# A change to a kernel

A Trainium2 kernel in raw Bass. Each change is traced through the code before it is run; then its result is given, and at the end why.

## The inputs

From the reference program:

~~~python
kernel_name = 'mk_decoder_postln_d1_seqx_r8_951b7f'
~~~

The reference program's inputs, by name, type and shape:

~~~text
x: float32 [32, 64, 256]
ctx_512: float32 [32, 64, 64]
L0_attn_Wq: float32 [256, 256]
L0_attn_Wk: float32 [256, 256]
L0_attn_Wv: float32 [256, 256]
L0_attn_Wg: float32 [256, 256]
L0_attn_Wp: float32 [256, 256]
L0_xattn_Wq: float32 [2048, 256]
L0_xattn_w_kc_q: float32 [16, 128, 192]
L0_xattn_w_kc_kv: float32 [16, 128, 64]
L0_xattn_W_qr: float32 [16, 192, 64]
L0_xattn_W_kr: float32 [16, 64, 64]
L0_xattn_Wo: float32 [256, 2048]
L0_ffn_gate_weight: float32 [32, 256]
L0_ffn_gate_up_proj: float32 [32, 192, 256]
L0_ffn_down_proj: float32 [32, 256, 96]
L0_ffn_layer_alpha: float32 []
~~~

## The kernel

This version passes the check below. Parts that the changes do not touch are left out, as marked.

~~~python
from contextlib import ExitStack
import numpy as np
import concourse.bass as bass
from concourse import mybir
F32 = mybir.dt.float32
F32R = mybir.dt.float32r
I32 = mybir.dt.int32
ALU = mybir.AluOpType
ACT = mybir.ActivationFunctionType
AX = mybir.AxisListType.X
P = 128
D = 256
KC = D // P
SEQ = 64
TOKENS = 32 * SEQ
TILES = 4
BT = TILES * P
BLOCKS = TOKENS // BT
SEQS = BT // SEQ
PAIRS = 8
QUADS = PAIRS // 2
SLOTS = 3 * QUADS
DC = 64
DQ = 192
HALF = DQ // 2
EXPERTS = 32
INTER = 96
TOPK = 8
TAU = 0.05
GROUP = 4
ROWS = GROUP * INTER // P
SHARE = INTER // ROWS
GROUPS = EXPERTS // GROUP
GW = GROUP * INTER
LN_EPS = 1e-5
RMS_EPS = float(np.finfo(np.float32).eps)
RSQRT_SEED = 1597463007.0
def build(nc, a, out, c_dram):
    ctx = ExitStack()
    sb = lambda stack, name, shape, dt=F32: stack.enter_context(nc.sbuf_tensor(name, shape, dt))
    sem = lambda name: ctx.enter_context(nc.semaphore(name))
    x2T_all = sb(ctx, "x2T_all", [P, KC, TOKENS])
    c_all = sb(ctx, "c_all", [P, BLOCKS * TILES, EXPERTS])
    ident = sb(ctx, "ident", [P, P])
# ... lines 45 to 63 left out
    u_w = sb(att, "u_w", [P, PAIRS, D])
    roped = sb(att, "roped", [P, 8, BT])
    kv = sb(att, "kv", [P, SEQS, DC])
    kt = sb(att, "kt", [P, SEQS, DC])
    bd = sb(att, "bd", [P, SEQS, P])
    bdT = sb(att, "bdT", [P, SEQS, P])
    prod = sb(att, "prod", [P, 4, BT])
    x1 = sb(att, "x1", [P, TILES, D])
    x2T = sb(att, "x2T", [P, KC, BT])
    gate_w = sb(att, "gate_w", [P, KC, EXPERTS])
    rev_index = sb(att, "rev_index", [P, EXPERTS])
# ... lines 75 to 79 left out
    rs = sb(att, "rs", [P, 8, TILES])
    prod2 = sb(att, "prod2", [P, 2, BT])
    ss = small[:, 0:4]
    nt = small[:, 12:24].rearrange("p (k t) -> p k t", t=4)
# ... lines 84 to 105 left out
    ffn = ExitStack()
    f_raw = sb(ffn, "f_raw", [P, 2, KC * 2 * GW + ROWS * D])
    f_hi = sb(ffn, "f_hi", [P, 2, KC * 2 * GW + ROWS * D], F32R)
    f_lo = sb(ffn, "f_lo", [P, 2, KC * 2 * GW + ROWS * D], F32R)
    cT = sb(ffn, "cT", [P, TOKENS])
    cb = sb(ffn, "cb", [P, 2, TOKENS])
    y_hi = sb(ffn, "y_hi", [P, KC, TOKENS], F32R)
    y_lo = sb(ffn, "y_lo", [P, KC, TOKENS], F32R)
    sg = sb(ffn, "sg", [P, 2, BT])
    su = sb(ffn, "su", [P, 2, BT])
    hc = sb(ffn, "hc", [P, 2, BT])
    h_hi = sb(ffn, "h_hi", [P, 3, BT], F32R)
    h_lo = sb(ffn, "h_lo", [P, 3, BT], F32R)
    res = sb(ffn, "res", [P, BLOCKS, TILES, D])
    fst = sb(ffn, "fst", [P, TILES, 6])
    fsm = sb(ffn, "fsm", [P, 32])
# ... lines 122 to 124 left out
    ffn.close()
    acc = x2T_all
    GU = KC * 2 * GW
    def gate_up(w, kc, gu, j):
        o = (kc * 2 + gu) * GW + j * P
        return w[:, o:o + P]
    def down(w, j, m):
        o = GU + j * D + m * P
        return w[:, o:o + P]
    ps = ctx.enter_context(nc.psum_tensor("ps", [P, 8, 512], F32))
    bank = lambda i: ps[:, i, :]
    KV_BANKS = (3, 5)
    FIRST_KV_BANKS = (4, 5)
    LOGITS = ps[:, 7, 0:TILES * EXPERTS]
    m_bank = lambda g, h: 4 + (g + h) % 2
    lq_bank = lambda b, g, j: 0 if g == QUADS - 1 and j == 1 and b < BLOCKS - 1 else 4 + 2 * j
    score_bank = lambda b: 2 if b < BLOCKS - 1 else 0
    turn_bank = lambda b: 2 - score_bank(b)
    made = lambda i: (prod[:, 0:2], prod[:, 2:4], prod2[:, 0:2])[i % 3]
    a_pair = lambda a, k: a[:, k % KC, k // KC // 2].rearrange("p (r h j c) -> p r h j c", h=2, j=2, c=32)[:, :, :, k // KC % 2]
    a_psum = lambda k: ps[:, k % 4, 0:384].rearrange("p (r h c) -> p r h c", h=2, c=32)
    LAST_LOGITS = ps[:, 4, 0:TILES * EXPERTS]
    s_ident, s_tables = sem("ident_loaded"), sem("tables_loaded")
# ... lines 148 to 180 left out
    s_own_v, s_kprod = sem("vector_own_steps"), sem("kv_products_ready")
# ... lines 182 to 187 left out
    s_g, s_up = sem("gate_in_psum"), sem("up_in_psum")
    s_sg, s_su, s_hc = sem("silu_ready"), sem("silu_up_ready"), sem("hidden_ready")
    s_hhi, s_hlo = sem("hidden_hi_ready"), sem("hidden_lo_ready")
    s_d, s_acc = sem("down_step_done"), sem("accumulated")
    s_res_end = sem("last_tiles_ready")
    s_ft, s_scale, s_res, s_out = sem("ffn_out_in_psum"), sem("final_scale_ready"), sem("result_ready"), sem("result_stored")
    class Own:
        def __init__(self, eng, s):
            self.eng, self.s, self.n = eng, s, 0
        def step(self, ins):
            ins.then_inc(self.s, 1)
            self.n += 1
            return self.n
        def need(self, n=None):
            self.eng.wait_ge(self.s, self.n if n is None else n)
        def restart(self):
            self.need()
            self.eng.sem_clear(self.s)
            self.n = 0
    def split_matmuls(pe, dst, l_hi, l_lo, r_hi, r_lo, first, last, check=False):
        pe.matmul(dst, l_hi, r_hi, start=first, stop=False, skip_group_check=check)
        pe.matmul(dst, l_hi, r_lo, start=False, stop=False, skip_group_check=check)
        return pe.matmul(dst, l_lo, r_hi, start=False, stop=last, skip_group_check=check)
    def rsqrt(dve, own, value, y, t, half):
        own.need()
        own.step(dve.tensor_scalar(y.bitcast(I32), value.bitcast(I32), -0.5, RSQRT_SEED, ALU.mult, ALU.add))
        for _ in range(3):
            own.need()
            own.step(dve.scalar_tensor_tensor(out=t, in0=y, scalar=half, in1=y, op0=ALU.mult, op1=ALU.mult))
            own.need()
            own.step(dve.scalar_tensor_tensor(out=y, in0=t, scalar=1.5, in1=y, op0=ALU.add, op1=ALU.mult))
# ... lines 219 to 233 left out
    STEPS = 2 * BLOCKS * ROWS
    NB = 2 * BLOCKS
    FIRST_ORDER = ((0, 0), (0, 1), (0, 2), (1, 0), (1, 1), (0, 3), (1, 2), (1, 3))
    LAST_ORDER = ((0, 0), (0, 1), (0, 2), (1, 0), (1, 1), (1, 2), (0, 3), (1, 3))
    def turn_of(nb, first, last=False):
        return FIRST_ORDER[nb] if first else LAST_ORDER[nb] if last else (nb // BLOCKS % 2, nb % BLOCKS)
    def place(k, first, last=False):
        return (*turn_of(k // ROWS, first, last), k % ROWS)
    cols = lambda n: slice(n * BT, (n + 1) * BT)
    def over_groups(eng, body):
        body(0, True, False)
        with eng.Fori(0, GROUPS // 2 - 2) as i:
            body(i + 1, False, False)
        body(GROUPS // 2 - 1, False, True)
    C_BANKS = (2, 3, 6, 4)
    def turn_c(pe, n):
        if n == LAST:
            pe.wait_ge(s_c, BLOCKS)
        else:
            pe.wait_ge(s_kept, 32 * LAST + 1)
        for t in range(TILES):
            src = rt[:, 3, t, :] if n == LAST else c_all[:, TILES * n + t, :]
            mm = pe.transpose(ps[0:EXPERTS, C_BANKS[n], t * P:(t + 1) * P], src, ident[:])
        mm.then_inc(s_ctp, 1)
    def cT_out(act, n):
        act.wait_ge(s_q, 24 * BLOCKS)
        act.wait_ge(s_ctp, n + 1)
        act.activation(cT[0:EXPERTS, cols(n)], ps[0:EXPERTS, C_BANKS[n], :], ACT.Copy).then_inc(s_cT, 1)
    def y_hi_out(act, n):
        src = x2T[:] if n == LAST else x2T_all[:, :, cols(n)]
        if n == LAST:
            act.wait_ge(s_x2T, 4 * BLOCKS)
        else:
            act.wait_ge(s_q, 24 * BLOCKS)
            act.wait_ge(s_kept, 32 * LAST + 1)
        act.activation(y_hi[:, :, cols(n)], src, ACT.Copy).then_inc(s_yhi, 1)
    def y_lo_out(pool, n):
        src = x2T[:] if n == LAST else x2T_all[:, :, cols(n)]
        pool.wait_ge(s_yhi, n + 1)
        for m in range(KC):
            ins = pool.tensor_tensor(y_lo[:, m, cols(n)], src[:, m], y_hi[:, m, cols(n)].bitcast(F32), ALU.subtract)
        ins.then_inc(s_ylo, 1)
    def f_hi_out(act, w, part):
        s = slice(part * 768, (part + 1) * 768)
        act.activation(f_hi[:, w, s], f_raw[:, w, s], ACT.Copy).then_inc(s_fhi, 1)
    F_PARTS = 6
    f_hi_step = lambda w, first, last: (20 if first else 14) if w == 0 else 2 if last else 4
    f_lo_step = lambda w, last: 15 if w == 0 else 3 if last else 5
    def f_lo_part(eng, w, g, part):
        eng.wait_ge(s_fhi, g * 3 + part // 2 + 1)
        s = slice(part * 384, (part + 1) * 384)
        ins = eng.tensor_tensor(f_lo[:, w, s], f_raw[:, w, s], f_hi[:, w, s].bitcast(F32), ALU.subtract)
        if part == F_PARTS - 1:
            ins.then_inc(s_flo, 1)
    def h_lo_out(eng, done, k, used=True):
        eng.wait_ge(s_hhi, done + 1)
        if used:
            eng.wait_ge(s_d, done - 2)
        if eng is nc.gpsimd and k == POOL_STEPS[0]:
            eng.wait_ge(s_hlo, done)
        eng.tensor_tensor(h_lo[:, k % 3], hc[:, k % 2], h_hi[:, k % 3].bitcast(F32), ALU.subtract).then_inc(s_hlo, 1)
    X2_STEPS, LOGITS_STEP, ROUTE_STEPS, TURN_C = (2, 4), 5, (8, 8, 9, 9, 10, 10), 11
    NORM2_STEP = 1
    FINAL_BANKS = (4, 4, 4, 0)
    POOL_STEPS = range(14, 22)
    TURN_OUT_STEPS, STATS_STEPS, SCALE_STEPS, APPLY_STEPS = (15, 18, 21), (15, 18, 22), (16, 19, 23), (17, 20)
    def final_sum(n):
        f = FINAL_BANKS[n]
        return ps[:, f:f + 2, :].rearrange("p k (t d) -> p (k t) d", d=D)
    def ffn_scalar(act, x2T_out):
        def body(it, first, last):
            base = it * STEPS
            def hi(k):
                act.wait_ge(s_hc, base + k + 1)
                if not first or k >= 3:
                    act.wait_ge(s_d, base + k - 2)
                act.activation(h_hi[:, k % 3], hc[:, k % 2], ACT.Copy).then_inc(s_hhi, 1)
            for k in range(STEPS):
                act.wait_ge(s_g, base + k + 1)
                if not first or k >= 2:
                    act.wait_ge(s_su, base + k - 1)
                act.activation(sg[:, k % 2], bank(2 * (k % 2)), ACT.Silu).then_inc(s_sg, 1)
                if not first or k >= 1:
                    hi(k - 1)
                if first and k in X2_STEPS:
                    for i in range(2):
                        x2T_out(LAST, 2 * X2_STEPS.index(k) + i, 4 + i)
# ... lines 321 to 328 left out
                if 0 <= part < 3:
                    if part == 0:
                        act.wait_ge(s_fload[1], it * 32 + 32)
                    f_hi_out(act, 1, part)
                part = k - f_hi_step(0, first, last)
                if 0 <= part < 3 and not last:
                    if part == 0:
                        act.wait_ge(s_fload[0], it * 32 + 64)
                        act.wait_ge(s_d, base + (6 if first else 4) * ROWS)
                    f_hi_out(act, 0, part)
                if last and k in APPLY_STEPS:
                    final_apply(APPLY_STEPS.index(k))
            if last:
                hi(STEPS - 1)
                final_apply(2)
                final_apply(3)
        def final_apply(n):
            y = final_sum(n)
            act.wait_ge(s_scale, n + 1)
            for t in range(2 if n == LAST else TILES):
                act.activation(res[:, n, t], y[:, t], ACT.Identity, bias=fscale[:, n, 1, t:t + 1],
                               scale=fscale[:, n, 0, t:t + 1]).then_inc(s_res, 1)
        over_groups(act, body)
    def ffn_pool(pool):
        for part in range(F_PARTS):
            f_lo_part(pool, 1, 1, part)
        y_lo_out(pool, LAST)
        for part in range(F_PARTS):
            f_lo_part(pool, 0, 2, part)
        for k in POOL_STEPS:
            h_lo_out(pool, (GROUPS // 2 - 1) * STEPS + k, k)
    def ffn_sync(sp, keep_x2):
        def load(w, g):
            sp.dma_start(f_raw[:, w, 0:GU], a["L0_ffn_gate_up_proj"][g]).then_inc(s_fload[w], 16)
            sp.dma_start(f_raw[:, w, GU:], a["L0_ffn_down_proj"][g]).then_inc(s_fload[w], 16)
        def load_c(w, g, n):
            rows = c_dram[g, :, cols(n)].unsqueeze(1).broadcast_to((GROUP, SHARE, BT))
            sp.dma_start(cb[:, w, cols(n)], rows).then_inc(s_cb[w][n], 16)
        def store_c(n):
            sp.wait_ge(s_cT, n + 1)
            sp.dma_start(c_dram.rearrange("g e t -> (g e) t")[:, cols(n)], cT[0:EXPERTS, cols(n)]).then_inc(s_cdram, 16)
            sp.wait_ge(s_cdram, 16 * n + 16)
            load_c(0, 0, n)
            load_c(1, 1, n)
        sp.wait_ge(s_qr, SLOTS * BLOCKS)
        sp.wait_ge(s_q, 24 * BLOCKS)
        sp.wait_ge(s_kept, 32 * LAST + 1)
        load(0, 0)
        for n in range(LAST):
            store_c(n)
        sp.wait_ge(s_sub, 8 * LAST + 4)
        load(1, 1)
        keep_x2(LAST)
        store_c(LAST)
        with sp.Fori(0, GROUPS // 2 - 1) as it:
            for w in range(2):
                sp.wait_ge(s_flo, 2 * it + w + 1)
                load(w, 2 * it + w + 2)
            for w in range(2):
                for n in range(BLOCKS):
                    sp.wait_ge(s_hc, it * STEPS + ROWS * max(BLOCKS * w + n + 1, FIRST_ORDER.index((w, n)) + 1))
                    load_c(w, 2 * it + w + 2, n)
        for n in range(BLOCKS):
            if n == LAST:
                sp.wait_ge(s_res_end, 2)
                sp.dma_start(out[n, :, 2:4], res[:, n, 2:4]).then_inc(s_out, 16)
                sp.wait_ge(s_res, TILES * n + 2)
                sp.dma_start(out[n, :, 0:2], res[:, n, 0:2]).then_inc(s_out, 16)
            else:
                sp.wait_ge(s_res, TILES * (n + 1))
                sp.dma_start(out[n], res[:, n]).then_inc(s_out, 16)
        sp.wait_ge(s_out, 16 * (BLOCKS + 1))
    def ffn_vector(dve, own, residual2, norm2, shift_logits, route):
        dve.sem_inc(s_acc, 1)
        def final_norm(n, part):
            y = final_sum(n)
            own.need()
            if part == 0:
                for t in range(TILES):
                    dve.wait_ge(s_ft, n + 1 + (n == LAST and t >= 2))
                    own.step(dve.bn_stats(fst[:, t, :], y[:, t]))
            else:
                for t in range(TILES):
                    own.step(dve.bn_aggr(fmv[:, t, :], fst[:, t, :]))
                own.need()
                own.step(dve.tensor_scalar(fnt[:, 0], fmv[:, :, 1], LN_EPS, None, ALU.add))
                own.step(dve.tensor_scalar(fnt[:, 1], fmv[:, :, 1], LN_EPS, -0.5, ALU.add, ALU.mult))
                rsqrt4(dve, own, fnt[:, 0], fscale[:, n, 0], fnt[:, 2], fnt[:, 3], fnt[:, 1])
                own.need()
                dve.scalar_tensor_tensor(out=fscale[:, n, 1], in0=fmv[:, :, 0], scalar=-1.0, in1=fscale[:, n, 0],
                                         op0=ALU.mult, op1=ALU.mult).then_inc(s_scale, 1)
                dve.wait_ge(s_scale, n + 1)
        def body(it, first, last):
            base = it * STEPS
            def lo(k):
                h_lo_out(dve, base + k, k, not first or k >= 3)
            def accumulate(nb):
                w, n = turn_of(nb, first, last)
                if first and w == 0 and n == LAST:
                    dve.wait_ge(s_kept, 32 * LAST + 17)
                dve.wait_ge(s_d, base + ROWS * (nb + 1))
                dve.wait_ge(s_acc, it * NB + nb + 1)
                halves = 2 if last and nb == NB - 1 else 1
                for i in range(halves):
                    s = slice(i * BT // halves, (i + 1) * BT // halves)
                    a = acc[:, :, n * BT + s.start:n * BT + s.stop]
                    dve.tensor_tensor(a, a, ps[:, 6:8, s], ALU.add).then_inc(s_acc, 1)
            for k in range(STEPS):
                w, n, j = place(k, first, last)
                dve.wait_ge(s_sg, base + k + 1)
                dve.wait_ge(s_up, base + k + 1)
                dve.tensor_tensor(su[:, k % 2], sg[:, k % 2], bank(2 * (k % 2) + 1), ALU.mult).then_inc(s_su, 1)
                if j == 0:
                    dve.wait_ge(s_cb[w][n], it * 16 + 16)
                if last and k - 2 in POOL_STEPS:
                    dve.wait_ge(s_hlo, base + k - 1)
                dve.wait_ge(s_su, base + k + 1)
                dve.tensor_tensor(hc[:, k % 2], su[:, k % 2], cb[:, w, cols(n)], ALU.mult).then_inc(s_hc, 1)
                if (k - 4) % ROWS == 0 and (not first or k >= 4):
                    accumulate((k - 4) // ROWS)
                if last and k == POOL_STEPS[-1] + 2:
                    dve.wait_ge(s_hlo, base + k - 1)
                if (not first or k >= 1) and not (last and k - 1 in POOL_STEPS):
                    lo(k - 1)
                for w, g in ((1, 2 * it + 1), (0, 2 * it + 2)):
                    part = k - f_lo_step(w, last)
                    if 0 <= part < F_PARTS and not first and not (last and w == 0):
                        f_lo_part(dve, w, g, part)
                if first and k == 0:
                    residual2(LAST, 3, 6)
                if first and k in (NORM2_STEP, NORM2_STEP + 1):
                    norm2(LAST, 2 + k - NORM2_STEP)
                if first and k == LOGITS_STEP + 1:
                    shift_logits(LAST, LAST_LOGITS)
                for part in range(6):
                    if first and k == ROUTE_STEPS[part]:
                        route(LAST, part)
                if last and k in STATS_STEPS:
                    final_norm(STATS_STEPS.index(k), 0)
                if last and k in SCALE_STEPS[0:2]:
                    final_norm(SCALE_STEPS.index(k), 1)
            if last:
                lo(STEPS - 1)
                final_norm(2, 1)
                accumulate(NB - 1)
                final_norm(3, 0)
                final_norm(3, 1)
                y = final_sum(LAST)
                for t in (2, 3):
                    dve.tensor_scalar(res[:, LAST, t], y[:, t], fmv[:, t, 0:1], fscale[:, LAST, 0, t:t + 1],
                                      ALU.subtract, ALU.mult).then_inc(s_res_end, 1)
        over_groups(dve, body)
    def ffn_up(pe, it, k, first, last=False):
        base = it * STEPS
        w, n, j = place(k, first, last)
        f = 2 * (k % 2)
        if j == 0 and n == 0:
            pe.wait_ge(s_fhi, 3 * (2 * it + w) + 3)
            pe.wait_ge(s_flo, 2 * it + w + 1)
        if first and j == 0 and w == 0:
            pe.wait_ge(s_ylo, n + 1)
        if first and k == 0:
            pe.wait_ge(s_sub, 8 * BLOCKS)
        if first and k == 1:
            pe.wait_ge(s_at, 4 * BLOCKS)
        if not first or k >= 2:
            pe.wait_ge(s_su, base + k - 1)
        for gu, s in ((0, s_g), (1, s_up)):
            for kc in range(KC):
                mm = split_matmuls(pe, bank(f + gu), gate_up(f_hi[:, w], kc, gu, j), gate_up(f_lo[:, w], kc, gu, j),
                                   y_hi[:, kc, cols(n)], y_lo[:, kc, cols(n)], kc == 0, kc == KC - 1)
            mm.then_inc(s, 1)
    def ffn_tensor(pe, turn_x2, logits):
        def body(it, first, last):
            base = it * STEPS
            def dn(k):
                w, n, j = place(k, first, last)
                pe.wait_ge(s_hlo, base + k + 1)
                if first and k == 0:
                    pe.wait_ge(s_r2, 4 * BLOCKS)
                if j == 0:
                    pe.wait_ge(s_acc, it * NB + k // ROWS + 1)
                for m in range(KC):
                    mm = split_matmuls(pe, bank(6 + m), down(f_hi[:, w], j, m), down(f_lo[:, w], j, m),
                                       h_hi[:, k % 3], h_lo[:, k % 3], j == 0, j == ROWS - 1)
                mm.then_inc(s_d, 1)
            def turn_out(n):
                pe.wait_ge(s_acc, it * NB + LAST_ORDER.index((1, n)) + 2)
                if n in (1, 2):
                    pe.wait_ge(s_res, TILES * n)
                if n == LAST:
                    pe.wait_ge(s_su, base + STEPS - 1)
                f = FINAL_BANKS[n]
                for t in range(TILES):
                    if n == LAST and t == 2:
                        pe.wait_ge(s_acc, it * NB + NB + 2)
                    for m in range(KC):
                        c = n * BT + t * P
                        mm = pe.transpose(ps[:, f + t // 2, (t % 2) * D + m * P:(t % 2) * D + (m + 1) * P],
                                          acc[:, m, c:c + P], ident[:])
                    if t == TILES - 1 or n == LAST and t == 1:
                        mm.then_inc(s_ft, 1)
            for k in range(STEPS):
                if not first or k >= 2:
                    ffn_up(pe, it, k, first, last)
                    dn(k - 2)
                if first and k in X2_STEPS:
                    pe.wait_ge(s_ct, 8 * BLOCKS)
                    pe.wait_ge(s_x2T, 4 * LAST + 2 * X2_STEPS.index(k))
                    for i in range(2):
                        turn_x2(LAST, 2 * X2_STEPS.index(k) + i, 4 + i)
                if first and k == LOGITS_STEP:
                    logits(LAST, LAST_LOGITS)
                if first and k == TURN_C:
                    turn_c(pe, LAST)
                if last and k in TURN_OUT_STEPS:
                    turn_out(TURN_OUT_STEPS.index(k))
            if last:
                dn(STEPS - 2)
                dn(STEPS - 1)
                turn_out(3)
        over_groups(pe, body)
    block = ctx.enter_context(nc.Block())
    LAST = BLOCKS - 1
    def over_blocks(linear, pairs, cross):
        linear(0)
        pairs(0, False, True)
        for b in range(LAST):
            cross(b, True)
            pairs(b + 1, True, b + 1 < LAST)
        cross(LAST, False)
    @block.sync
    def _(sp):
        def load_x(b):
            sp.dma_start(xb[:], a["x"][b]).then_inc(s_xb, 16)
        def load_kv(b):
            for h in range(2):
                sp.dma_start(kv[64 * h:64 * h + 64, :, :], a["ctx_512"][b]).then_inc(s_kv, 16)
        load_x(0)
        sp.dma_start(ident[:], a["ident"]).then_inc(s_ident, 16)
        for i, name in enumerate(("L0_attn_Wq", "L0_attn_Wk", "L0_attn_Wv", "L0_attn_Wg")):
            sp.dma_start(raw_w[i], a[name]).then_inc(s_raw0[i], 16)
# ... lines 571 to 584 left out
        def keep_x2(b):
            sp.wait_ge(s_x2T, 4 * b + 4)
            sp.dma_start(x2T_all[:, :, bass.ts(b, BT)], x2T[:]).then_inc(s_kept, 16)
        def keep_c(b):
            sp.wait_ge(s_c, b + 1)
            sp.dma_start(c_all[:, bass.ts(b, TILES), :], rt[:, 3, :, :]).then_inc(s_kept, 16)
        def next_kv(b):
            sp.wait_ge(s_bd, 2 * b + 2)
            load_kv(b + 1)
        def next_x(b):
            sp.wait_ge(s_r1, 2 * b + 2)
            load_x(b + 1)
# ... lines 597 to 607 left out
    def _(pool):
# ... lines 609 to 612 left out
        def rope_kv(b):
            pool.wait_ge(s_kv, 32 * b + 32)
            for lo, src in ((0, 32), (32, 0)):
                sink = ropek[:, 1, lo:lo + 32].unsqueeze(1).broadcast_to((P, SEQS, 32))
                pool.tensor_tensor(kt[:, :, lo:lo + 32], kv[:, :, src:src + 32], sink, ALU.mult).then_inc(s_kprod, 1)
            pool.wait_ge(s_kprod, 3 * b + 2)
            pool.tensor_tensor(kv[:], kv[:], cosk, ALU.mult).then_inc(s_kprod, 1)
        def sum_kv(b):
            pool.wait_ge(s_kprod, 3 * b + 3)
            pool.tensor_tensor(kt[:], kv[:], kt[:], ALU.add).then_inc(s_kvr, 1)
        def diagonal(b):
            pool.wait_ge(s_kprod, 3 * b + 3)
            for h in range(2):
                r = slice(64 * h, 64 * h + 64)
                if h:
                    pool.wait_ge(s_bd, 2 * b + 1)
                pool.tensor_tensor(bd[r, :, 64 * h:64 * h + 64], kv[r], kt[r], ALU.add).then_inc(s_bd, 1)
            pool.wait_ge(s_bd, 2 * b + 2)
        def linear(b):
            rope_kv(b)
            diagonal(b)
        def pairs(b, later, following):
            if later:
                pool.wait_ge(s_uo, 4 * b)
            for t in range(SLOTS):
                for k in range(2):
                    pool.wait_ge(s_rp, 24 * b + 2 * t + k + 1)
                    if t >= 4 and k == 0:
                        pool.wait_ge(s_qr, SLOTS * b + t - 3)
                    pool.tensor_tensor(roped[:, 2 * (t % 4) + k], made(2 * t + k)[:, 0], made(2 * t + k)[:, 1], ALU.add)\
                        .then_inc(s_rope, 1)
        def cross(b, following):
            if following:
                if b:
                    pool.wait_ge(s_c, b)
                rope_kv(b + 1)
                pool.wait_ge(s_nrm, 8 * b + 2)
                sum_kv(b + 1)
            else:
                for n in range(LAST):
                    y_lo_out(pool, n)
                    for part in range(F_PARTS if n == 0 else 0):
                        f_lo_part(pool, 0, 0, part)
        over_blocks(linear, pairs, cross)
        ffn_pool(pool)
    @block.scalar
    def _(act):
        def squares(b):
            act.wait_ge(s_xb, 16 * b + 16)
            for t in range(TILES):
                act.activation(xn[:, t], xb[:, t], ACT.Square, accum_out=ss[:, t:t + 1]).then_inc(s_ss, 1)
        def xT_hi_out(b, m, s_in, s_done):
            act.wait_ge(s_in, 2 * b + m + 1)
            act.activation(xT_hi[:, m], bank((6, 7)[m]), ACT.Copy).then_inc(s_done, 1)
        def tanh(b, i):
            act.wait_ge(s_pj, 8 * b + i + 1)
            act.activation(qkgv[:, (0, 1, 2, 3, 6, 7, 4, 5)[i]], bank(6 + i % 2), ACT.Tanh, scale=0.5).then_inc(s_th, 1)
        def x2T_out(b, t, f):
            act.wait_ge(s_x2t, 4 * b + t + 1)
            if t == 0:
                act.wait_ge(s_kept, 32 * b + 1)
            act.activation(x2T[:, :, t * P:(t + 1) * P],
                           ps[:, f, 0:KC * P].rearrange("p (c s) -> p c s", c=KC), ACT.Copy).then_inc(s_x2T, 1)
        def bdT_out(b, i):
            act.wait_ge(s_bdt, 2 * b + i + 1)
            f = KV_BANKS[i] if b else FIRST_KV_BANKS[i]
            act.activation(bdT[:, 4 * i:4 * i + 4, :].rearrange("p s n -> p (s n)"), bank(f), ACT.Copy)\
                .then_inc(s_bdT, 1)
        def a_hi_out(k):
            act.wait_ge(s_aps, k + 1)
            act.activation(a_pair(a_hi, k), a_psum(k), ACT.Copy).then_inc(s_ahi, 1)
        def linear(b):
            squares(b)
            def w_hi_out(i):
                act.wait_ge(s_raw0[i], 16)
                act.activation(w_hi[:, i], raw_w[i], ACT.Copy).then_inc(s_whi, 1)
# ... lines 689 to 695 left out
            for g in range(QUADS):
                act.wait_ge(s_mps, g + 1)
                act.activation(m_w[0:64, g, :], ps[0:64, m_bank(g, 0), 0:6 * DC], ACT.Copy).then_inc(s_m, 1)
                tanh(b, 2 + g)
            tanh(b, 6)
# ... lines 701 to 711 left out
        def lq_out(b, p):
            f = lq_bank(b, p // 2, p % 2)
            act.wait_ge(s_qr, SLOTS * b + 3 * (p // 2) + 3)
            act.activation(lq[:, p].rearrange("p (h n) -> p h n", h=2), ps[:, f:f + 2, 0:256], ACT.Copy)\
                .then_inc(s_lq, 1)
        def pairs(b, later, following):
# ... lines 718 to 728 left out
            for p in range(PAIRS - 2):
                lq_out(b, p)
            for m in range(2 if following else 0):
                xT_hi_out(b + 1, m, s_xt, s_xthi)
            lq_out(b, PAIRS - 2)
            lq_out(b, PAIRS - 1)
        def cross(b, following):
            n = b + 1
            def expo(t):
                for i in range(2):
                    w = e[:, t % 2, i * 512:(i + 1) * 512]
                    act.wait_ge(s_sub, 8 * b + 2 * t + i + 1)
                    act.activation(w, w, ACT.Exp).then_inc(s_exp, 1)
            def turned(t):
                act.wait_ge(s_tp, 4 * b + t + 1)
                act.activation(at[:, t % 2], ps[:, turn_bank(b):turn_bank(b) + 2, :].rearrange("p k (r s) -> p (k r) s", s=P), ACT.Copy)\
                    .then_inc(s_at, 1)
            def context(t):
                for h in range(2):
                    act.wait_ge(s_av, 8 * b + 2 * t + h + 1)
                    act.activation(ct[:, :, 64 * h:64 * h + 64], bank(4 + h).rearrange("p (r s) -> p r s", s=SEQ),
                                   ACT.Copy).then_inc(s_ct, 1)
            xout = lambda t: x2T_out(b, t, 5)
            def diagonal():
                act.wait_ge(s_kvr, n)
                act.wait_ge(s_seqfree, n)
                for h in range(2):
                    r = slice(64 * h, 64 * h + 64)
                    act.activation(bd[r, :, 64 * h:64 * h + 64], kt[r], ACT.Copy).then_inc(s_bd, 1)
            if following:
# ... lines 759 to 810 left out
    def _(dve):
# ... lines 812 to 832 left out
        def rms(b):
            dve.wait_ge(s_ss, 4 * b + 4)
            own.need()
            own.step(dve.tensor_scalar(nt[:, 0], ss, 1.0 / D, RMS_EPS, ALU.mult, ALU.add))
            own.step(dve.tensor_scalar(nt2[:, 0], ss, -0.5 / D, -0.5 * RMS_EPS, ALU.mult, ALU.add))
            rsqrt4(dve, own, nt[:, 0], nt[:, 1], nt[:, 2], nt2[:, 1], nt2[:, 0])
            own.need()
            for t in range(TILES):
                dve.tensor_scalar(xn[:, t], xb[:, t], nt[:, 1, t:t + 1], None, ALU.mult).then_inc(s_xn, 1)
        def xT_lo_out(b, m, s_in, s_done):
            dve.wait_ge(s_in, 2 * b + m + 1)
            dve.tensor_tensor(xT_lo[:, m], bank(6 + m), xT_hi[:, m].bitcast(F32), ALU.subtract).then_inc(s_done, 1)
        def silu(b, i):
            dve.wait_ge(s_th, 8 * b + i + 1)
            dst = qkgv[:, (0, 1, 2, 3, 6, 7)[i]]
            dve.scalar_tensor_tensor(out=dst, in0=dst, scalar=1.0, in1=bank(6 + i % 2), op0=ALU.add, op1=ALU.mult)\
                .then_inc(s_pa, 1)
        def masked(b):
            dve.wait_ge(s_st, b + 1)
            dve.tensor_tensor(st[:].rearrange("p (t n) -> p t n", n=P), bank(6).rearrange("p (t n) -> p t n", n=P),
                              mask[:].unsqueeze(1).broadcast_to((P, TILES, P)), ALU.mult).then_inc(s_sm, 1)
        def gated(b, m):
            dve.wait_ge(s_ot, 2 * b + m + 1)
            dve.scalar_tensor_tensor(out=gT[:, m], in0=gT[:, m], scalar=1.0, in1=bank((7, 6)[m]),
                                     op0=ALU.add, op1=ALU.mult).then_inc(s_og, 1)
        def residual1(b, i):
            dve.wait_ge(s_y, 2 * b + i + 1)
            dve.scalar_tensor_tensor(
                out=xn[:, 2 * i:2 * i + 2], in0=bank(7 - i).rearrange("p (t n) -> p t n", n=D), scalar=1.0 / 16,
                in1=xb[:, 2 * i:2 * i + 2], op0=ALU.mult, op1=ALU.add).then_inc(s_r1, 1)
        def norm1(b):
            dve.wait_ge(s_r1, 2 * b + 2)
            own.need()
            norm_rows(xn, 0, TILES, s_x1)
        def a_lo_out(k):
            dve.wait_ge(s_ahi, k + 1)
            dve.tensor_tensor(a_pair(a_lo, k), a_psum(k), a_pair(a_hi, k).bitcast(F32), ALU.subtract).then_inc(s_alo, 1)
# ... lines 870 to 872 left out
            def w_lo_out(i):
                dve.wait_ge(s_whi, i + 1)
                dve.tensor_tensor(w_lo[:, i], raw_w[i], w_hi[:, i].bitcast(F32), ALU.subtract).then_inc(s_wlo, 1)
# ... lines 876 to 910 left out
        def times(dst, src, table):
            return dve.tensor_tensor(
                t64(dst), t64(bank(src)), ropeq[:, table, :].unsqueeze(1).broadcast_to((P, SEQS, SEQ)), ALU.mult)
        def pairs(b, later, following):
            def side(t, i):
                if later and t == 2 and i == 3:
                    shift_logits(b - 1, LOGITS)
                if following and t == 4 and i == 3:
                    rms(b + 1)
                for place, part in ((7, 0), (10, 2)) if following else ((4, 0), (7, 2), (10, 4)):
                    if later and t == place and i == 3:
                        route(b - 1, part)
                        route(b - 1, part + 1)
# ... lines 924 to 936 left out
        def shift(b, t):
# ... lines 938 to 941 left out
            for i in range(2):
# ... lines 943 to 948 left out
                dve.tensor_tensor(heads(e[:, t % 2, i * 512:(i + 1) * 512]), sc, bc(m, SEQ), ALU.subtract)\
                    .then_inc(s_sub, 1)
        def normalise(b, t, halves=(0, 1)):
            for i in halves:
                dve.wait_ge(s_exp, 8 * b + 2 * t + i + 1)
                w = heads(e[:, t % 2, i * 512:(i + 1) * 512])
                own.need()
                own.step(dve.tensor_reduce(sm[:, 0, 8 * i:8 * i + 8], w, AX, ALU.add))
                own.need()
                own.step(dve.reciprocal(sm[:, 1, 8 * i:8 * i + 8], sm[:, 0, 8 * i:8 * i + 8]))
                own.need()
                dve.tensor_tensor(w, w, bc(sm[:, 1, 8 * i:8 * i + 8], SEQ), ALU.mult).then_inc(s_nrm, 1)
        def residual2(b, t, f):
            dve.wait_ge(s_uo, 4 * b + t + 1)
            if t == 0:
                dve.wait_ge(s_x1c, b + 1)
            dve.tensor_tensor(x1[:, t], ps[:, f, 0:D], x1[:, t], ALU.add).then_inc(s_r2, 1)
        def norm2(b, t):
            dve.wait_ge(s_r2, 4 * b + t + 1)
            own.need()
            norm_rows(x1, t, 1, s_x2)
# ... lines 970 to 993 left out
        row = lambda k: rs[:, k, :]
        rb = lambda k: bc(row(k), EXPERTS)
        def tt(o, x, y, op):
            own.need()
            own.step(dve.tensor_tensor(o, x, y, op))
        def red(o, x, op):
            own.need()
            own.step(dve.tensor_reduce(o, x, AX, op))
        def shift_logits(b, place):
            lg = place.rearrange("p (t x) -> p t x", x=EXPERTS)
            dve.wait_ge(s_lg, b + 1)
            red(row(0), lg, ALU.max)
            own.need()
            dve.tensor_tensor(r0, lg, rb(0), ALU.subtract).then_inc(s_lsub, 1)
        def route(b, part):
            if part == 0:
                dve.wait_ge(s_lexp, b + 1)
                red(row(1), r1, ALU.add)
                own.need()
                own.step(dve.reciprocal(row(2), row(1)))
                tt(r0, r1, rb(2), ALU.mult)
            elif part == 1:
                own.need()
                for t in range(TILES):
                    own.step(dve.max(top[:, t, :], r0[:, t]))
                own.need()
                for t in range(TILES):
                    own.step(dve.match_replace(r1[:, t], top[:, t, :], r0[:, t], -1.0))
                own.need()
                own.step(dve.scalar_tensor_tensor(out=r2, in0=r1, scalar=0.0, in1=r0, op0=ALU.is_lt, op1=ALU.mult))
            elif part == 2:
                red(row(0), r2, ALU.add)
                own.step(dve.tensor_tensor(row(3), top[:, :, 7], neg.broadcast_to((P, TILES)), ALU.mult))
                own.step(dve.tensor_scalar(rs[:, 4, 0:1], neg, -1.0, 1.0, ALU.mult, ALU.add))
                own.need()
                own.step(dve.tensor_scalar(row(1), row(0), 1e-12, None, ALU.max))
                own.step(dve.scalar_tensor_tensor(out=row(3), in0=top[:, :, 0], scalar=rs[:, 4, 0:1], in1=row(3),
                                                  op0=ALU.mult, op1=ALU.add))
                own.need()
                own.step(dve.reciprocal(row(2), row(1)))
                own.step(dve.tensor_tensor(r1, r0, rb(3), ALU.is_equal))
                own.need()
                own.step(dve.tensor_tensor(r2, r2, rb(2), ALU.mult))
            elif part == 3:
                own.need()
                own.step(dve.tensor_tensor(r1, r1, rev_index[:].unsqueeze(1).broadcast_to((P, TILES, EXPERTS)),
                                           ALU.mult))
                red(row(5), r1, ALU.max)
                own.step(dve.tensor_scalar(r0, r2, alpha[:, 0:1], None, ALU.mult))
                tt(r1, r1, rb(5), ALU.is_equal)
                tt(r1, r1, r2, ALU.mult)
            elif part == 4:
                red(row(6), r0, ALU.max)
                own.need()
                own.step(dve.tensor_scalar(row(7), row(6), TAU, None, ALU.is_lt))
                own.step(dve.scalar_tensor_tensor(out=r2, in0=r0, scalar=TAU, in1=r2, op0=ALU.is_ge, op1=ALU.mult))
                tt(r1, r1, rb(7), ALU.mult)
                tt(r2, r2, r1, ALU.add)
            else:
                red(row(0), r2, ALU.add)
                own.need()
                own.step(dve.tensor_scalar(row(1), row(0), 1e-12, None, ALU.max))
                own.need()
                own.step(dve.reciprocal(row(2), row(1)))
                own.need()
                dve.wait_ge(s_kept, 32 * b + 1)
                dve.tensor_tensor(r3, r2, rb(2), ALU.mult).then_inc(s_c, 1)
# ... lines 1061 to 1117 left out
    def _(pe):
        def turn_x(b, m, s_in, s_done):
            for t in range(TILES):
                pe.wait_ge(s_in, 4 * b + t + 1)
                mm = pe.transpose(ps[:, 6 + m, t * P:(t + 1) * P], xn[:, t, m * P:(m + 1) * P], ident[:])
            mm.then_inc(s_done, 1)
# ... lines 1124 to 1142 left out
        def self_scores(b):
            pe.wait_ge(s_th, 8 * b + 7)
            for t in range(TILES):
                s = slice(t * P, (t + 1) * P)
                for kc in range(KC):
                    mm = pe.matmul(ps[:, 6, s], kT[:, kc, s], qT[:, kc, s], start=kc == 0, stop=kc == KC - 1)
            mm.then_inc(s_st, 1)
        def self_context(b, m):
            if m == 0:
                pe.wait_ge(s_th, 8 * b + 8)
                pe.wait_ge(s_pa, 6 * b + 6)
                pe.wait_ge(s_sm, b + 1)
            for t in range(TILES):
                s = slice(t * P, (t + 1) * P)
                mm = pe.matmul(ps[:, 7 - m, s], v[:, t, m * P:(m + 1) * P], st[:, s], start=True, stop=True)
            mm.then_inc(s_ot, 1)
        def attn_out(b, i):
            pe.wait_ge(s_og, 2 * b + 2)
            for t in (2 * i, 2 * i + 1):
                for kc in range(KC):
                    mm = pe.matmul(ps[:, 7 - i, (t % 2) * D:(t % 2 + 1) * D], gT[:, kc, t * P:(t + 1) * P],
                                   wp[:, kc, :], start=kc == 0, stop=kc == KC - 1)
            mm.then_inc(s_y, 1)
        def turn_kv(b, i, f):
            pe.wait_ge(s_bd, 2 * b + 2)
            for q in range(4 * i, 4 * i + 4):
                mm = pe.transpose(ps[:, f, (q % 4) * P:(q % 4 + 1) * P], bd[:, q, :], ident[:])
            mm.then_inc(s_bdt, 1)
# ... lines 1171 to 1186 left out
        def fold_a(k0, k1):
            pe.wait_ge(s_raw1, 32)
            for k in range(k0, k1):
                p, kc = k // KC, k % KC
                if k >= 4:
                    pe.wait_ge(s_alo, k - 3)
                l = [raw_wq[:, 2 * p + h, kc * P:(kc + 1) * P] for h in range(2)]
                for h in range(2):
                    mm = pe.matmul(a_psum(k)[:, :, h], l[h], raw_kcq[:, 2 * p + h, :].rearrange("p (r c) -> p r c", c=32),
                                   start=True, stop=True)
                mm.then_inc(s_aps, 1)
# ... lines 1198 to 1210 left out
        def turn_x2(b, t, f):
            pe.wait_ge(s_x2, 4 * b + t + 1)
            for m in range(KC):
                mm = pe.transpose(ps[:, f, m * P:(m + 1) * P], x1[:, t, m * P:(m + 1) * P], ident[:])
            mm.then_inc(s_x2t, 1)
        def logits(b, place):
            pe.wait_ge(s_x2T, 4 * b + 4)
            for t in range(TILES):
                for kc in range(KC):
                    mm = pe.matmul(place[:, t * EXPERTS:(t + 1) * EXPERTS], x2T[:, kc, t * P:(t + 1) * P],
                                   gate_w[:, kc, :], start=kc == 0, stop=kc == KC - 1)
            mm.then_inc(s_lg, 1)
        def keep_warm(n, f=0):
            for _ in range(n):
                pe.matmul(ps[:, f, 0:2 * P], ones[:, 0:P], ones[:], start=True, stop=True)
# ... lines 1226 to 1334 left out
        def cross(b, following):
            n = b + 1
            def turn(t):
                for p in range(PAIRS):
                    if p % 4 == 0:
                        pe.wait_ge(s_nrm, 8 * b + 2 * t + p // 4 + 1)
                    mm = pe.transpose(ps[:, turn_bank(b) + p // 4, (p % 4) * P:(p % 4 + 1) * P], e[:, t % 2, p * P:(p + 1) * P],
                                      ident[:])
                mm.then_inc(s_tp, 1)
            def context(t):
# ... lines 1345 to 1349 left out
                for h in range(2):
# ... lines 1351 to 1354 left out
                    pe.matmul(bank(4 + h), bd[:, 2 * t + h, :], at[:, t % 2, :, 64 * h:64 * h + 64],
                              start=True, stop=True).then_inc(s_av, 1)
            def project(t):
                f = 4 if following else 6
                pe.wait_ge(s_ct, 8 * b + 2 * t + 2)
                if not following and t >= 1:
                    pe.wait_ge(s_r2, 4 * b + t)
                for c in range(PAIRS):
                    mm = pe.matmul(ps[:, f, 0:D], ct[:, c, :], u_w[:, (c + 4 * (t // 2)) % 8, :],
                                   start=c == 0, stop=c == PAIRS - 1)
                mm.then_inc(s_uo, 1)
            def xout(t):
                pe.wait_ge(s_ct, 8 * b + 6)
                if t >= 1:
                    pe.wait_ge(s_x2T, 4 * b + t)
                turn_x2(b, t, 5)
# ... lines 1371 to 1439 left out
def _constants():
# ... lines 1441 to 1444 left out
    def table(dim):
        inv = (f(1.0) / np.power(f(10000.0), np.arange(0, dim, 2, dtype=f) / f(dim))).astype(f)
        ang = np.repeat(np.arange(SEQ, dtype=f)[:, None] * inv[None, :], 2, axis=1)
        return np.sin(ang).astype(f), np.cos(ang).astype(f)
    sin, cos = table(DQ)
    rows = np.stack([np.tile(t, (1, 4)) for u in (np.arange(i, i + 32) for i in (0, 32, 64))
# ... lines 1451 to 1454 left out
    c["ropek"] = np.ascontiguousarray(np.tile(np.stack([cos, sin], axis=1), (2, 1, 1))).astype(f)
    c["rev_index"] = np.tile(np.arange(EXPERTS, 0, -1, dtype=f)[None], (P, 1))
    return c
def kernel(**inputs):
# ... lines 1459 to 1483 left out
    aps = {n: nc.dram_tensor("in_" + n, v.shape, mybir.dt.from_np(v.dtype), kind="ExternalInput").ap()
           for n, v in arrays.items()}
    out = nc.dram_tensor("out", (BLOCKS, P, TILES, D), F32, kind="ExternalOutput").ap()
    c_dram = nc.dram_tensor("routing", (GROUPS, GROUP, TOKENS), F32).ap()
# ... lines 1488 to 1491 left out
~~~

## The check

Each version is built for the chip and then run in the instruction-level simulator with its race detector on. The run must end, and the outputs must be finite and agree with the reference within bounds. A version can fail by a data race, a semaphore race, a deadlock, NaN or inf, wrong values, a read of memory that it has not written, or a refusal by the build. The simulator fills memory that was never written with NaN and refuses most reads of bytes that still belong to an earlier tile. The race detector takes semaphore waits and drains, with what follows from them, as order. Queue order serves between TensorE's matmuls and transposes, except in the row-tile case below; on another engine it does not order a compute instruction's write after an earlier compute instruction's read, whatever the distance. It also counts as data races, when nothing orders them, two engines on one PSUM bank and 32-partition quadrant, reads included; two matmuls from different row tiles of one tiling mode into one bank and quadrant; and two Pool instructions in which different Q7 cores both read or both write the same 16 partitions, the cores being counted from each operand's start partition. A wait on an engine's compute instruction covers its earlier compute instructions. Most reads of SBUF or PSUM bytes last written under another tensor's name are refused, padding included.

## Change 1, to the kernel above

~~~diff
--- before.py
+++ after.py
@@ -294,9 +294,10 @@
         eng.tensor_tensor(h_lo[:, k % 3], hc[:, k % 2], h_hi[:, k % 3].bitcast(F32), ALU.subtract).then_inc(s_hlo, 1)
     X2_STEPS, LOGITS_STEP, ROUTE_STEPS, TURN_C = (2, 4), 5, (8, 8, 9, 9, 10, 10), 11
     NORM2_STEP = 1
-    FINAL_BANKS = (4, 4, 4, 0)
+    FINAL_BANKS = (4, 4, 4, 6)
     POOL_STEPS = range(14, 22)
-    TURN_OUT_STEPS, STATS_STEPS, SCALE_STEPS, APPLY_STEPS = (15, 18, 21), (15, 18, 22), (16, 19, 23), (17, 20)
+    TURN_OUT_STEPS, STATS_STEPS, SCALE_STEPS, APPLY_STEPS = (15, 18, 21), (15, 18, 21), (16, 19, 22), (17, 20)
+    TOKEN_STEPS = range(6 * ROWS, 8 * ROWS)
     def final_sum(n):
         f = FINAL_BANKS[n]
         return ps[:, f:f + 2, :].rearrange("p k (t d) -> p (k t) d", d=D)
@@ -390,10 +391,10 @@
                     load_c(w, 2 * it + w + 2, n)
         for n in range(BLOCKS):
             if n == LAST:
-                sp.wait_ge(s_res_end, 2)
-                sp.dma_start(out[n, :, 2:4], res[:, n, 2:4]).then_inc(s_out, 16)
-                sp.wait_ge(s_res, TILES * n + 2)
-                sp.dma_start(out[n, :, 0:2], res[:, n, 0:2]).then_inc(s_out, 16)
+                for t in range(2):
+                    sp.wait_ge(s_res_end, t + 1)
+                    sp.wait_ge(s_res, TILES * n + t + 1)
+                    sp.dma_start(out[n, :, t:4:2], res[:, n, t:4:2]).then_inc(s_out, 16)
             else:
                 sp.wait_ge(s_res, TILES * (n + 1))
                 sp.dma_start(out[n], res[:, n]).then_inc(s_out, 16)
@@ -428,11 +429,8 @@
                     dve.wait_ge(s_kept, 32 * LAST + 17)
                 dve.wait_ge(s_d, base + ROWS * (nb + 1))
                 dve.wait_ge(s_acc, it * NB + nb + 1)
-                halves = 2 if last and nb == NB - 1 else 1
-                for i in range(halves):
-                    s = slice(i * BT // halves, (i + 1) * BT // halves)
-                    a = acc[:, :, n * BT + s.start:n * BT + s.stop]
-                    dve.tensor_tensor(a, a, ps[:, 6:8, s], ALU.add).then_inc(s_acc, 1)
+                a = acc[:, :, cols(n)]
+                dve.tensor_tensor(a, a, ps[:, 6:8, :], ALU.add).then_inc(s_acc, 1)
             for k in range(STEPS):
                 w, n, j = place(k, first, last)
                 dve.wait_ge(s_sg, base + k + 1)
@@ -444,7 +442,7 @@
                     dve.wait_ge(s_hlo, base + k - 1)
                 dve.wait_ge(s_su, base + k + 1)
                 dve.tensor_tensor(hc[:, k % 2], su[:, k % 2], cb[:, w, cols(n)], ALU.mult).then_inc(s_hc, 1)
-                if (k - 4) % ROWS == 0 and (not first or k >= 4):
+                if (k - 4) % ROWS == 0 and (not first or k >= 4) and not (last and k - 4 in TOKEN_STEPS):
                     accumulate((k - 4) // ROWS)
                 if last and k == POOL_STEPS[-1] + 2:
                     dve.wait_ge(s_hlo, base + k - 1)
@@ -465,12 +463,10 @@
                         route(LAST, part)
                 if last and k in STATS_STEPS:
                     final_norm(STATS_STEPS.index(k), 0)
-                if last and k in SCALE_STEPS[0:2]:
+                if last and k in SCALE_STEPS:
                     final_norm(SCALE_STEPS.index(k), 1)
             if last:
                 lo(STEPS - 1)
-                final_norm(2, 1)
-                accumulate(NB - 1)
                 final_norm(3, 0)
                 final_norm(3, 1)
                 y = final_sum(LAST)
@@ -512,26 +508,56 @@
                     mm = split_matmuls(pe, bank(6 + m), down(f_hi[:, w], j, m), down(f_lo[:, w], j, m),
                                        h_hi[:, k % 3], h_lo[:, k % 3], j == 0, j == ROWS - 1)
                 mm.then_inc(s_d, 1)
+            def sum_turned():
+                pe.wait_ge(s_acc, it * NB + TOKEN_STEPS[0] // ROWS + 1)
+                for t in range(TILES):
+                    for m in range(KC):
+                        c = LAST * BT + t * P
+                        pe.matmul(final_sum(LAST)[:, t, m * P:(m + 1) * P], acc[:, m, c:c + P], ident[:],
+                                  start=t % 2 == 0 and m == 0, stop=False, is_transpose=True, skip_group_check=True)
+            def dn_tokens(k):
+                w, n, j = place(k, first, last)
+                end = k == STEPS - 1
+                row = slice(GU + j * D, GU + (j + 1) * D)
+                def high(t):
+                    h = h_hi[:, k % 3, t * P:(t + 1) * P]
+                    for f in (f_hi, f_lo):
+                        pe.matmul(final_sum(LAST)[:, t], h, f[:, w, row], start=False, stop=False, skip_group_check=True)
+                def low(t):
+                    return pe.matmul(final_sum(LAST)[:, t], h_lo[:, k % 3, t * P:(t + 1) * P], f_hi[:, w, row],
+                                     start=False, stop=end, skip_group_check=True)
+                pe.wait_ge(s_hhi, base + k + 1)
+                for t in range(2 if end else TILES):
+                    high(t)
+                pe.wait_ge(s_hlo, base + k + 1)
+                for t in range(TILES):
+                    if end and t >= 2:
+                        high(t)
+                    mm = low(t)
+                    if end and t % 2 == 1:
+                        mm.then_inc(s_ft, 1)
+                if not end:
+                    mm.then_inc(s_d, 1)
             def turn_out(n):
                 pe.wait_ge(s_acc, it * NB + LAST_ORDER.index((1, n)) + 2)
                 if n in (1, 2):
                     pe.wait_ge(s_res, TILES * n)
-                if n == LAST:
-                    pe.wait_ge(s_su, base + STEPS - 1)
                 f = FINAL_BANKS[n]
                 for t in range(TILES):
-                    if n == LAST and t == 2:
-                        pe.wait_ge(s_acc, it * NB + NB + 2)
                     for m in range(KC):
                         c = n * BT + t * P
                         mm = pe.transpose(ps[:, f + t // 2, (t % 2) * D + m * P:(t % 2) * D + (m + 1) * P],
                                           acc[:, m, c:c + P], ident[:])
-                    if t == TILES - 1 or n == LAST and t == 1:
-                        mm.then_inc(s_ft, 1)
+                mm.then_inc(s_ft, 1)
             for k in range(STEPS):
                 if not first or k >= 2:
                     ffn_up(pe, it, k, first, last)
-                    dn(k - 2)
+                    if last and k - 2 == TOKEN_STEPS[0]:
+                        sum_turned()
+                    if last and k - 2 in TOKEN_STEPS:
+                        dn_tokens(k - 2)
+                    else:
+                        dn(k - 2)
                 if first and k in X2_STEPS:
                     pe.wait_ge(s_ct, 8 * BLOCKS)
                     pe.wait_ge(s_x2T, 4 * LAST + 2 * X2_STEPS.index(k))
@@ -544,9 +570,8 @@
                 if last and k in TURN_OUT_STEPS:
                     turn_out(TURN_OUT_STEPS.index(k))
             if last:
-                dn(STEPS - 2)
-                dn(STEPS - 1)
-                turn_out(3)
+                dn_tokens(STEPS - 2)
+                dn_tokens(STEPS - 1)
         over_groups(pe, body)
     block = ctx.enter_context(nc.Block())
     LAST = BLOCKS - 1
~~~

### Trace

1. The diff, hunk by hunk.
 - Constants: `FINAL_BANKS[3]` goes from 0 to 6. The third stats step becomes 21 and the third scale step 22. `TOKEN_STEPS = range(18, 24)`, since `ROWS` = 3 and `STEPS` = 24.
 - Sync: block 3's two stores become `t:4:2` stores on `s_res_end`, `s_res`, `s_out`.
 - `accumulate`: one full-width add, no halves.
 - DVE loop: accumulate is skipped when `last and k - 4 in TOKEN_STEPS`. `final_norm(2, 1)` moves into the loop; `accumulate(NB - 1)` goes.
 - PE: `sum_turned` and `dn_tokens` are added on banks 6 and 7. `turn_out` loses its block 3 branches, and the tail calls `dn_tokens` twice.

2. Coverage of steps. `LAST_ORDER` positions 6 and 7 are (0,3) and (1,3), so steps 18..23 are exactly block 3 with w = 0 and then w = 1. DVE accumulates in the last body at k = 1 (nb = -1), 4, 7, 10, 13, 16, 19 (nb = 0..5). k = 22 gives k - 4 = 18 and is skipped. At k = 1, k - 4 = -3 is not in the range, so the previous trip's (1,3) is still added. Each of the eight contributions lands once.

3. Does `sum_turned` see a complete `acc` and free banks? It runs at PE k = 20, after `ffn_up(20)`, and waits for `s_acc` at `it * 8 + 6 + 1`. `s_acc` starts at 1 from `sem_inc`, and accumulate nb leaves it * 8 + nb + 2. The value it * 8 + 7 is therefore nb = 5 done, which covers the earlier nb = -1 add into block 3's columns. It also covers the DVE read of banks 6:8 for dn(15..17). Both the data and the banks are ordered by that one wait.

4. Written bits. `final_sum(LAST)` is `ps[:, 6:8]`, with t = 0,1 in bank 6 and t = 2,3 in bank 7. `start=t % 2 == 0 and m == 0` is true for t = 0 and t = 2, once per bank, with 128 output partitions. The Trainium skill's PSUM page says `first_mm` clears the bits of the whole 2 KiB bank over the quadrants written. The remaining three transposes of each bank then meet clear bits and overwrite. Does a transpose leave the bits set, so that the next matmuls add? The same page excepts only bf16- and fp8-output transposes; an fp32 transpose set its bits. `acc`, `ident` and `ps` are F32, so that case applies. The later `start=False` matmuls add onto x2 plus the earlier sums.

5. Operands of `dn_tokens`. A matmul gives lhsT.T @ rhs. lhsT is `h[:, k % 3, 128 tokens]` and rhs is `f[:, w, GU + j*D : GU + (j+1)*D]`, [128, 256]. The output is [128 tokens, 256], half a bank. The old `down` slices start at `GU + j * D + m * P`, the same columns. The terms are hi·hi, hi·lo and lo·hi, as in `split_matmuls`. All operands are F32R at full 128 rows, so there are no row tiles. For step 23, t = 0,1 get `high` before the wait and t = 2,3 inside the loop: each t once.

6. Are the h buffers safe? `high` waits `s_hhi` at base + k + 1 and `low` waits `s_hlo` at base + k + 1. ACT's `hi(k + 3)` waits `s_d` at base + k + 1, and `dn_tokens` puts that increment on its last `low`, after all reads. Example: `hi(21)` waits base + 19, met by dn_tokens(18). `hi(23)` and `lo(23)` wait base + 21, met by dn_tokens(20). Step 23 gives no `s_d`, leaving base + 23. The old reader of base + 24 was `accumulate(7)`, which is removed; the largest printed wait now is base + 21.

7. f buffers: w = 0 must survive to step 20. ACT's refill has `and not last`, and DVE's lo refill has `not (last and w == 0)`, so nothing printed rewrites it. Some ACT lines (321 to 328) are left out; the diff does not alter them.

8. Progress around k = 19..21.
 - DVE k = 19 waits `s_hlo` base + 18 (pool step 17), then `s_d` base + 18, which PE gives at k = 19.
 - PE k = 20 needs that accumulate, then hhi/hlo(18).
 - PE k = 21 does `ffn_up(21)` on `s_su` base + 20 (DVE k = 19), dn_tokens(19), then `turn_out(2)` with `s_acc` it * 8 + 7 and `s_res` 8. `s_res` 8 is `final_apply(1)` at ACT k = 20, needing `s_scale` 2 from DVE k = 19.
 - DVE k = 21 does stats(2) on `s_ft` 3, given by that `turn_out(2)`. None of PE's needs lies beyond DVE k = 19 or ACT k = 20, so no cycle closes.
 - DVE k = 22 computes scale 3 with no PE wait.

9. The tail. hi(23) needs `s_hc` base + 24 from DVE k = 23. lo(22) at k = 23 needs `s_hhi` base + 23 and `s_d` base + 20; lo(23) follows. PE dn_tokens(22) needs hlo(22), and dn_tokens(23) needs hlo(23). DVE waits for `s_ft` only after lo(23), so it reaches every producer first.

10. Final banks. `s_ft` is 3 after the three turn_outs, 4 at t = 1 of step 23 and 5 at t = 3. `final_norm(3, 0)` waits 4 for t = 0,1 (bank 6) and 5 for t = 2,3 (bank 7). After the increment to 4, PE writes only bank 7, while DVE reads only bank 6. ACT's `final_apply(3)` waits `s_scale` 4, issued after all stats through `own.need()`, and reads t = 0,1 in bank 6. DVE's last two `tensor_scalar` read bank 7. The engines stay in separate banks. For n = 2, ACT reads banks 4,5 after `s_scale` 3, and PE writes them no more.

11. Does removing PE's `s_su` wait for block 3 expose anything? It protected banks 0 and 1 from `ffn_up`'s readers; block 3 no longer uses those banks.

12. Stores. `s_res` is 12 after blocks 0..2, then 13 and 14. For t = 0, tiles 0 and 2 are stored after `s_res_end` 1 (tile 2) and `s_res` 13 (tile 0). For t = 1, tiles 1 and 3 after 2 and 14. Five DMAs give 80 = 16 * 5, the final wait. Step-2 slices are ordinary [step, count] patterns with contiguous 256-element rows.

13. Builder side: `is_transpose=True` with a chosen `start` is a new call form. The output dtype equals the input's, as the skill asks of transposes. Lines of `rsqrt4` and parts of ACT's body are left out, and the finding does not rest on them.

14. Weighing: no fault was followed to a failure. The riskiest new access is the turned sum in banks 6 and 7, accumulated onto by later matmuls. It is closed by `pe.wait_ge(s_acc, it * NB + TOKEN_STEPS[0] // ROWS + 1)` with the per-bank `start`. The forecast is that the version passes, with some residue on the transpose-then-accumulate call.

Verdict before the run: it passes the check (chance of passing: 86 in 100).

### Result

The version passed the check.

## Why change 1 passed

A near version failed with a data race:

~~~text
PsumBankConflict: PSUM bank conflict (core 0): DVE READ(ps) and the earlier PE WRITE(ps) both use PSUM bank 6, partitions 0-31, and nothing orders them: the earlier instruction is PE instruction #4613 and engine DVE is only synchronized with PE instructions through #4612.
Prior Instruction I-9448 :  PE Matmult out=[dt.float32@ps_set+3328:[[4096, 128], [1, 256]]] in=[dt.float32r@f_hi_set+4352:[[4608, 128], [1, 256]], dt.float32r@h_lo_set+1152:[[1536, 128], [1, 128]]] start_tensor_calc=False stop_tensor_calc=True tile_size=(128, 128) tile_position=(0, 0)  update:S[ffn_out_in_psum]++1
[cut]
~~~

From that version to this one:

~~~diff
--- before.py
+++ after.py
@@ -407,5 +407,5 @@
             if part == 0:
                 for t in range(TILES):
-                    dve.wait_ge(s_ft, n + 1 + (t if n == LAST else 0))
+                    dve.wait_ge(s_ft, n + 1 + (n == LAST and t >= 2))
                     own.step(dve.bn_stats(fst[:, t, :], y[:, t]))
             else:
@@ -535,5 +535,5 @@
                         high(t)
                     mm = low(t)
-                    if end:
+                    if end and t % 2 == 1:
                         mm.then_inc(s_ft, 1)
                 if not end:
~~~

The tightest place is the end of `dn_tokens(STEPS - 1)`. There PE finishes banks 6 and 7 while DVE starts `bn_stats`, and two tiles share each bank. `if end and t % 2 == 1:` raises `s_ft` only after `low(1)` and `low(3)`. `dve.wait_ge(s_ft, n + 1 + (n == LAST and t >= 2))` asks 4 for t = 0,1 and 5 for t = 2,3, so a bank's last PE write comes before DVE's first read of it.

The near version incremented after every tile and waited on `n + 1 + (t if n == LAST else 0)`. With `s_ft` at 4, DVE could read tile 0 while `low(1)` was still due in the same bank. The message shows this: the PE write at offset 3328 = 6 * 512 + 256 is tile 1 in bank 6, its `h_lo` offset 1152 = 2 * 512 + 128 is step 23's second token tile, and DVE is synchronized only through #4612 while this is #4613.

Disjoint columns do not help. The stated check and the Trainium skill's PSUM page both forbid two engines on one bank and quadrant at once, and the skill says the chip raises an error there.

Adding onto the turned sum holds because each bank gets one `start` and, by the same page, an fp32 transpose sets its bits.

The trace in hindsight. Step 10 decided it: `s_ft` reaches 4 after t = 1, and PE then writes only bank 7 while DVE reads bank 6. The near version broke exactly that separation. Step 14 ranked the turned sum as riskiest, though the run places the nearby failure at the bank hand-over. Recounted: `s_acc` it * 8 + 7, `s_d` ending at base + 23, `s_res` 13 and 14, and 5 * 16 = 80 for the stores all hold. Step 7 rested partly on left-out ACT lines, and step 13 left the builder's view of `is_transpose=True` with a chosen `start` open; the pass settles both for build and simulator.

To carry over. When matmuls finish several tiles in one PSUM bank and quadrant with no wait for the reader between them, and another engine reads them, check that the awaited count is raised only after the last write to that bank and quadrant, not after the tile being read.
